# A change to a kernel

A Trainium2 kernel in raw Bass for eight cores. Each change is traced through the code before it is run; then its result is given, and at the end why.

## The inputs

From the reference program:

~~~python
kernel_name = 'mk_sandwich_d1_jaxref_1024_bdba94'
def setup_inputs(seed: int = 0):
    np.random.seed(seed)
    _w = jnp.asarray
    def _L0_attn_setup():
        import jax, jax.numpy as jnp
        import numpy as np
        B, S, H = (8, 2048, 1024)
        key = jax.random.key(seed)
        k1, k2, k3 = jax.random.split(key, 3)
        x = jax.random.normal(k1, (B, S, H), dtype=jnp.float32)
        W_qkv = jax.random.normal(k2, (3 * H, H), dtype=jnp.float32) / np.sqrt(H)
        W_out = jax.random.normal(k3, (H, H), dtype=jnp.float32) / np.sqrt(H)
        return {'x': x, 'W_qkv': W_qkv, 'W_out': W_out}
    _L0_attn_in = _L0_attn_setup()
    def _L0_ffn_setup():
        import jax, jax.numpy as jnp
        import numpy as np
        NUM_EXPERTS = 8
        TOP_K = 2
        key = jax.random.key(seed)
        ks = jax.random.split(key, 4)
        B, S, H, F = (4, 4096, 1024, 4096)
        x = jax.random.normal(ks[0], (B, S, H), dtype=jnp.float32)
        router_w = jax.random.normal(ks[1], (H, NUM_EXPERTS), dtype=jnp.float32) * 0.02
        w1 = jax.random.normal(ks[2], (H, F), dtype=jnp.float32) * 0.02
        b1 = jnp.zeros((F,), dtype=jnp.float32)
        w2 = jax.random.normal(ks[3], (F, H), dtype=jnp.float32) * 0.02
        b2 = jnp.zeros((H,), dtype=jnp.float32)
        return {'x': x, 'router_w': router_w, 'w1': w1, 'b1': b1, 'w2': w2, 'b2': b2}
    _L0_ffn_in = _L0_ffn_setup()
    _d = {
        "L0_attn_x": _L0_attn_in["x"],
        "L0_attn_W_qkv": _L0_attn_in["W_qkv"],
        "L0_attn_W_out": _L0_attn_in["W_out"],
        "L0_ffn_router_w": _L0_ffn_in["router_w"],
        "L0_ffn_w1": _L0_ffn_in["w1"],
        "L0_ffn_b1": _L0_ffn_in["b1"],
        "L0_ffn_w2": _L0_ffn_in["w2"],
        "L0_ffn_b2": _L0_ffn_in["b2"],
    }
    _x0 = _d["L0_attn_x"]
    _d["L0_attn_x"] = jax.random.normal(jax.random.fold_in(jax.random.key(seed), 1), (4, 4096, 1024), dtype=_x0.dtype)
    del _x0
    return _d
~~~

## The kernel

This version passes the check below.

~~~python
import numpy as np
import ml_dtypes
import concourse.bass as bass
import concourse.mybir as mybir
from concourse.bass_utils import run_bass_kernel_spmd
F32 = mybir.dt.float32
BF16 = mybir.dt.bfloat16
AF = mybir.ActivationFunctionType
ALU = mybir.AluOpType
AX = mybir.AxisListType.X
H = 1024
HC = 8
TQ = 2048
NQT = 16
NQG = 4
TKV = 4096
NKT = 32
FF = 4096
NFC = 32
NTP = 16
ENGINES = ("sync", "gpsimd", "vector", "scalar", "tensor")
SEM_OF = {"vector": "vS", "scalar": "sS", "tensor": "tS", "gpsimd": "gS"}
RING = {"sync": ("ySy", 16), "gpsimd": ("yGp", 24)}
SEM_NAMES = (["vS", "sS", "tS", "gS"]
             + [f"ySy{i}" for i in range(16)]
             + [f"yGp{i}" for i in range(24)])
class Queues:
    def __init__(self):
        self.items = {e: [] for e in ENGINES}
        self.count = {n: 0 for n in SEM_NAMES}
        self.issued = {"sync": 0, "gpsimd": 0}
    def put(self, eng, fn, after=(), sig=True):
        name = SEM_OF[eng] if sig else None
        if sig:
            self.count[name] += 1
        self.items[eng].append((tuple(t for t in after if t), fn, name, 1))
        return (name, self.count[name]) if sig else None
    def dma(self, eng, fn, after=()):
        base, size = RING[eng]
        k = self.issued[eng]
        self.issued[eng] += 1
        name = f"{base}{k % size}"
        turn = [(name, self.count[name])] if self.count[name] else []
        self.count[name] += 16
        self.items[eng].append((tuple(t for t in after if t) + tuple(turn),
                                fn, name, 16))
        return (name, self.count[name])
    def now(self, eng):
        n = SEM_OF[eng]
        return (n, self.count[n]) if self.count[n] else None
    def emit(self, block, sems):
        for eng in ENGINES:
            def body(e, items=self.items[eng]):
                seen = {}
                for after, fn, name, inc in items:
                    for s, v in after:
                        if v > seen.get(s, 0):
                            e.wait_ge(sems[s], v)
                            seen[s] = v
                    ins = fn(e)
                    if name is not None:
                        ins.then_inc(sems[name], inc)
            getattr(block, eng)(body)
def build_program():
    nc = bass.Bass("TRN2", target_bir_lowering=False)
    def dram(name, shape, dt, kind="ExternalInput"):
        return nc.dram_tensor(name, shape, dt, kind=kind).ap()
    xo = dram("xo", [TQ, H], F32)
    xr = dram("xr", [TQ, H], F32)
    wq = dram("wq", [H, H], F32)
    wk = dram("wk", [H, H], F32)
    wv = dram("wv", [H, H], F32)
    wo = dram("wo", [H, H], F32)
    w1 = dram("w1", [H, FF], F32)
    w2 = dram("w2", [FF, H], F32)
    b1r = dram("b1r", [128, 32], F32)
    b2t = dram("b2t", [128, H], F32)
    rwr = dram("rwr", [128, 64], F32)
    idb = dram("idb", [128, 128], BF16)
    y = dram("y", [TQ, H], F32, "ExternalOutput")
    qs = dram("qs", [NQT, 128, H], BF16, "Internal")
    x2s = dram("x2s", [NQT, 128, H], F32, "Internal")
    xns = dram("xns", [TQ, H], BF16, "Internal")
    Q = Queues()
    V = lambda fn, after=(), sig=True: Q.put("vector", fn, after, sig)
    A = lambda fn, after=(), sig=True: Q.put("scalar", fn, after, sig)
    G = lambda fn, after=(), sig=True: Q.put("gpsimd", fn, after, sig)
    DS = lambda o, i, after=(): Q.dma(
        "sync", lambda e, o=o, i=i: e.dma_start(o, i), after)
    DG = lambda o, i, after=(): Q.dma(
        "gpsimd", lambda e, o=o, i=i: e.dma_start(o, i), after)
    DT = lambda o, i, after=(): Q.dma(
        "sync", lambda e, o=o, i=i: e.dma_start_transpose(o, i), after)
    def MM(o, l, m, first, last, after=(), sig=False):
        return Q.put("tensor", lambda e, o=o, l=l, m=m, f=first, s=last:
                     e.matmul(o, l, m, start=f, stop=s), after, sig)
    def TP(o, i, after=(), sig=False):
        return Q.put("tensor", lambda e, o=o, i=i:
                     e.transpose(o, i, ident[:, :]), after, sig)
    KB = 1024
    arena = nc.alloc_sbuf_tensor("arena", [128, 212800], mybir.dt.uint8)
    base = nc.sbuf_base - 212800
    def at(name, cols, dt, off):
        return nc.alloc_sbuf_tensor_at(name, [128, cols], dt,
                                       offset=base + off)
    R1, R2 = 0, 64 * KB
    T1, T2, AM, BM = 128 * KB, 144 * KB, 160 * KB, 176 * KB
    ST, QT, SM = 192 * KB, 200 * KB, 204 * KB
    xnT = at("xnT", HC * TKV, BF16, R1)
    w1b = at("w1b", HC * FF, BF16, R1)
    xn = at("xn", NKT * H, BF16, R2)
    w2b = at("w2b", NFC * H, BF16, R2)
    wqb = at("wqb", HC * H, BF16, T1)
    wkb = at("wkb", HC * H, BF16, T2)
    wvb = at("wvb", HC * H, BF16, T1)
    wob = at("wob", HC * H, BF16, T2)
    am = at("am", HC * H, BF16, AM)
    bm = at("bm", HC * H, BF16, AM)
    qst = [at(f"qst{n}", 4 * H, BF16, o)
           for n, o in enumerate((ST, BM, BM + 8 * KB))]
    pb = [at(f"pb{p}", TKV, BF16, T1 + p * 8 * KB) for p in range(2)]
    pT = [at(f"pT{p}", NKT * 128, BF16, T2 + p * 8 * KB) for p in range(2)]
    xf = [at(f"xf{p}", H, F32, BM + p * 4 * KB) for p in range(3)]
    xnb = [at(f"xnb{p}", H, BF16, BM + 12 * KB + p * 2 * KB) for p in range(2)]
    ub = [at(f"ub{p}", H, BF16, ST + p * 2 * KB) for p in range(2)]
    uT = [at(f"uT{p}", H, BF16, ST + 4 * KB + p * 2 * KB) for p in range(2)]
    qt = [at(f"qt{p}", H, BF16, QT + p * 2 * KB) for p in range(2)]
    x2T = [at(f"x2T{p}", HC * 512, BF16, T1 + p * 8 * KB) for p in range(2)]
    h1 = [at("h1a", 16 * 512, BF16, T2), at("h1b", 16 * 512, BF16, AM)]
    x2r = [at(f"x2r{p}", H, F32, BM + p * 4 * KB) for p in range(2)]
    yt = [at(f"yt{p}", H, F32, BM + 8 * KB + p * 4 * KB) for p in range(2)]
    b2b = at("b2b", H, F32, ST)
    small = [SM]
    def sm(name, cols, dt=F32):
        t = at(name, cols, dt, small[0])
        small[0] += (cols * (4 if dt is F32 else 2) + 31) // 32 * 32
        assert small[0] <= 212800
        return t
    ident = sm("ident", 128, BF16)
    eps = sm("eps", 1)
    mhalf = sm("mhalf", 1)
    b1f = sm("b1f", 32)
    rwb = sm("rwb", 64, BF16)
    st = sm("st", 4 * 12)
    mva = sm("mva", 2 * NKT)
    rsa = sm("rsa", NKT)
    nma = sm("nma", NKT)
    nmx = sm("nmx", 8)
    lsm = sm("lsm", 8)
    esm = sm("esm", 8)
    cfs = sm("cfs", 8)
    lws = sm("lws", 8)
    nmi = sm("nmi", 2)
    lsu = sm("lsu", 2)
    lin = sm("lin", 2)
    st1 = sm("st1", 2 * 12)
    st2 = sm("st2", 2 * 12)
    mv1 = sm("mv1", 2 * 2)
    mv2 = sm("mv2", 2 * 2)
    rs1 = sm("rs1", 2)
    rs2 = sm("rs2", 2)
    nm1 = sm("nm1", 2)
    nm2 = sm("nm2", 2)
    rl = sm("rl", 32)
    rmx = sm("rmx", 4)
    rex = sm("rex", 32)
    rsu = sm("rsu", 4)
    rt8 = sm("rt8", 32)
    rw4 = sm("rw4", 8)
    sc = sm("sc", 2 * 4)
    s2 = sm("s2", 2 * 4)
    ve = sm("ve", 2)
    sr = sm("sr", 2)
    pAll = nc.alloc_psum_tensor("pAll", [128, 4096], F32)
    bank = [pAll[:, b * 512:(b + 1) * 512] for b in range(8)]
    pair = [pAll[:, b * 1024:(b + 1) * 1024] for b in range(4)]
    tbank = [pAll[:, b * 512:(b + 1) * 512].bitcast(BF16) for b in range(8)]
    t_eps = V(lambda e: e.memset(eps[:, :], 1e-5))
    t_mh = V(lambda e: e.memset(mhalf[:, :], -0.5))
    t_tab = A(lambda e: e.activation(rex[:, 0:1], eps[:, 0:1], AF.Ln),
              [t_eps])
    t_q, t_k, t_x = [], [[], []], []
    def fetch_x(t, after=()):
        src = xo if t < NQT else xr
        row = (t % NQT) * 128
        t_x.append(DG(xn[:, t * H:(t + 1) * H], src[row:row + 128, :], after))
    t_id = DS(ident[:, :], idb[:, :])
    t_b1 = DS(b1f[:, :], b1r[:, :])
    def fetch_k(c, half):
        row = slice(c * 128, (c + 1) * 128)
        k = slice(half * 512, (half + 1) * 512)
        t_k[half].append(DG(wkb[:, c * H + half * 512:c * H + half * 512 + 512],
                            wk[row, k]))
    for c in range(HC):
        t_q.append(DG(wqb[:, c * H:(c + 1) * H],
                      wq[c * 128:(c + 1) * 128, :]))
        fetch_k(c, c // 4)
        if c == 3:
            for n in range(4):
                fetch_k(n, 1)
    for c in range(4, HC):
        if c == 7:
            fetch_x(1)
        fetch_k(c, 0)
        if c == 4:
            fetch_x(0)
    for t in range(2, NQT):
        fetch_x(t)
    t_xT = [None] * NKT
    def keys(t):
        return xnT[:, t * H:(t + 1) * H].rearrange("p (c k) -> p c k", c=HC)
    def keys4(t, c, n=4):
        return xnT[:, t * H:(t + n) * H].rearrange(
            "p (t c k) -> p c t k", t=n, c=HC)[:, c]
    t_ln = [None] * NKT
    t_rs = {}
    units = [[t] for t in range(12)] + [[t, t + 1] for t in range(12, NKT, 2)]
    def columns(u, buf):
        t = units[u]
        return buf[:, t[0]:t[-1] + 1]
    def moments(u):
        t = units[u]
        return mva[:, 2 * t[0]:2 * t[-1] + 2].rearrange("p (t k) -> p t k",
                                                        k=2)
    def stats_x(u):
        agg = []
        for t in units[u]:
            s = (t % 4) * 12
            xt = xn[:, t * H:(t + 1) * H]
            a = V(lambda e, s=s, xt=xt: e.bn_stats(st[:, s:s + 6],
                                                   xt[:, 0:512]), [t_x[t]])
            b = V(lambda e, s=s, xt=xt: e.bn_stats(st[:, s + 6:s + 12],
                                                   xt[:, 512:1024]))
            agg.append(V(lambda e, s=s, t=t: e.bn_aggr(
                mva[:, 2 * t:2 * t + 2], st[:, s:s + 12]), [a, b]))
        mv, r = moments(u), columns(u, rsa)
        a = A(lambda e: e.activation(r, mv[:, :, 1], AF.Ln, bias=eps[:, 0:1]),
              agg + [t_eps])
        t_rs[u] = A(lambda e: e.activation(r, r, AF.Exp, scale=-0.5), [a])
    def apply_x(u):
        mv, r, m = moments(u), columns(u, rsa), columns(u, nma)
        a = V(lambda e: e.scalar_tensor_tensor(m, mv[:, :, 0], -1.0, r,
                                               ALU.mult, ALU.mult), [t_rs[u]])
        for t in units[u]:
            xt = xn[:, t * H:(t + 1) * H]
            t_ln[t] = V(lambda e, xt=xt, t=t: e.tensor_scalar(
                xt, xt, rsa[:, t:t + 1], nma[:, t:t + 1], ALU.mult, ALU.add),
                [a])
            if t >= NTP:
                t_xT[t] = DT(keys(t), xt, [t_ln[t]])
    units_done = [0]
    applied = [0]
    def norm_apply():
        if applied[0] < units_done[0]:
            apply_x(applied[0])
            applied[0] += 1
    def norm_next():
        u = units_done[0]
        stats_x(u)
        if applied[0] < u:
            norm_apply()
        units_done[0] += 1
    free = {}
    def transpose_x(t):
        b = 6 + t % 2
        for j in range(HC):
            tok = TP(tbank[b][:, j * 128:(j + 1) * 128],
                     xn[:, t * H + j * 128:t * H + (j + 1) * 128],
                     [t_ln[t], t_id, free[b]] if j == 0 else (), j == HC - 1)
        dst = keys(t)
        src = tbank[b].rearrange("p (c t) -> p c t", c=HC)
        t_xT[t] = free[b] = A(lambda e: e.copy(dst, src), [tok])
    t_am = [[None] * HC, [None] * HC]
    part = [at(f"part{i}", 512, F32, R2 + 32 * KB + i * 2 * KB)
            for i in range(HC)]
    rest = [at(f"rest{i}", 512, F32, R2 + 48 * KB + i * 2 * KB)
            for i in range(4)]
    t_part = [None] * HC
    def am_step(i, half, c, b, first, last, aft):
        return MM(bank[b], wqb[:, c * H + i * 128:c * H + (i + 1) * 128],
                  wkb[:, c * H + half * 512:c * H + (half + 1) * 512],
                  first, last, aft, last)
    def scaled(eng, o, b, tok):
        if eng == "act":
            return A(lambda e: e.mul(o, bank[b], 0.03125), [tok])
        return V(lambda e: e.tensor_scalar(o, bank[b], 0.03125, None,
                                           ALU.mult), [tok])
    def am_cols(i, half):
        return am[:, i * H + half * 512:i * H + (half + 1) * 512]
    for c in range(4):
        for i in range(HC):
            tok = am_step(i, 0, c, i, c == 0, c == 3,
                          [t_q[c], t_k[0][c]] if i == 0 else ())
            if c == 3:
                t_part[i] = free[i] = scaled("dve" if i % 2 else "act",
                                             part[i][:, :], i, tok)
    for rows in (range(4), range(4, HC)):
        for c in range(4):
            for i in rows:
                aft = [t_k[1][c]] if i == 0 else []
                if c == 0:
                    aft.append(free[i])
                am_step(i, 1, c, i, c == 0, False, aft)
    for c in range(4, HC):
        for i in range(HC):
            tok = am_step(i, 1, c, i, False, c == HC - 1,
                          [t_q[c], t_k[1][c]] if i == 0 else ())
            if c == HC - 1:
                t_am[1][i] = free[i] = scaled("dve" if i % 2 else "act",
                                              am_cols(i, 1), i, tok)
    norm_next()
    last_bank = (0, 1, 2, 3, 4, 5, 7, 6)
    t_last = [None] * HC
    def last_step(i, c):
        aft = [t_k[0][c]] if i == 0 else []
        if c == 4:
            aft.append(free[last_bank[i]])
        t_last[i] = am_step(i, 0, c, last_bank[i], c == 4, c == HC - 1, aft)
    def last_out(i):
        b, o, p = last_bank[i], am_cols(i, 0), part[i][:, :]
        if i % 2 == 0:
            t_am[0][i] = free[b] = V(lambda e: e.scalar_tensor_tensor(
                o, bank[b], 0.03125, p, ALU.mult, ALU.add),
                [t_last[i], t_part[i]])
        else:
            r = rest[i // 2][:, :]
            free[b] = scaled("act", r, b, t_last[i])
            t_am[0][i] = G(lambda e: e.tensor_tensor(o, r, p, ALU.add),
                           [free[b], t_part[i]])
    for c in range(4, 7):
        for i in range(7):
            last_step(i, c)
    norm_apply()
    transpose_x(0)
    norm_next()
    for i in range(7):
        last_step(i, 7)
        if i == 0:
            last_out(0)
            norm_apply()
    for c in range(4, HC):
        last_step(7, c)
    t_amm = t_last[7]
    for i in (1, 6, 3, 2, 5, 4, 7):
        last_out(i)
    t_v, t_o = [], []
    for c in range(0, HC, 2):
        t_v.append(DG(
            wvb[:, c * H:(c + 2) * H].rearrange("p (c o) -> p c o", c=2),
            wv[c * 128:(c + 2) * 128, :].rearrange("(c p) o -> p c o", p=128),
            [t_amm]))
        t_o.append(DG(
            wob[:, c * H:(c + 2) * H].rearrange("p (c o) -> p c o", c=2),
            wo[c * 128:(c + 2) * 128, :].rearrange("(c p) o -> p c o", p=128),
            [t_amm]))
    for t in range(NQT, NKT):
        fetch_x(t, t_am[0] if t == NQT else ())
    t_rw = DG(rwb[:, :], rwr[:, :])
    t_qt, t_s = {}, {}
    def load_q(i):
        t_qt[i] = DS(qt[i % 2][:, :], qs[i],
                     [t_qs[i], t_s.get((i - 2, 3))])
    t_qs = [None] * NQT
    rot = [0]
    def next_free():
        b = rot[0] % 6
        rot[0] += 1
        return b
    def q_part(g, j, b, t0, n):
        for i in range(HC):
            aft = []
            if i == 0:
                aft = t_xT[4 * g + t0:4 * g + t0 + n]
                if t0 == 0:
                    aft.append(free[b])
            if g == 0 and t0 == 0 and j % 4 == 0:
                aft.append(t_am[j // 4][i])
            tok = MM(bank[b][:, t0 * 128:(t0 + n) * 128],
                     am[:, i * H + j * 128:i * H + (j + 1) * 128],
                     keys4(4 * g + t0, i, n),
                     i == 0, i == HC - 1, aft, i == HC - 1)
        return tok
    def q_out(g, j, b, tok, toks):
        o = qst[g % 3][:, :].rearrange("p (k j t) -> p k j t", k=4,
                                       j=HC)[:, :, j]
        s = bank[b].rearrange("p (k t) -> p k t", k=4)
        war = t_qs[4 * (g - 3)] if g >= 3 else None
        free[b] = A(lambda e: e.copy(o, s), [tok, war])
        toks.append(free[b])
    t_qo = []
    def store_q(g):
        d = DS(qs[4 * g:4 * g + 4].rearrange("k p f -> p k f"),
               qst[g % 3][:, :].rearrange("p (k f) -> p k f", k=4), t_qo[g])
        for k in range(4):
            t_qs[4 * g + k] = d
    t_bm = []
    def form_b(n):
        hc, half = n // 2, n % 2
        b = next_free()
        for c in range(HC):
            aft = [free[b]] if c == 0 else []
            if n == 0:
                aft += [t_v[c // 2], t_o[c // 2]]
            tok = MM(bank[b], wvb[:, c * H + hc * 128:c * H + (hc + 1) * 128],
                     wob[:, c * H + half * 512:c * H + (half + 1) * 512],
                     c == 0, c == HC - 1, aft, c == HC - 1)
        o = bm[:, hc * H + half * 512:hc * H + (half + 1) * 512]
        free[b] = A(lambda e: e.copy(o, bank[b]), [tok])
        t_bm.append(free[b])
    norm_at = {1: (0, 2, 5, 7), 3: (6,)}
    for g in range(NQG):
        toks = []
        if g == 0:
            first = [(4, 0), (5, 1), (6, 3), (7, 2), (0, 4), (1, 5)]
            for j, b in first[:2]:
                q_part(0, j, b, 0, 1)
            transpose_x(1)
            for j, b in first[2:4]:
                q_part(0, j, b, 0, 1)
            norm_next()
            norm_next()
            norm_apply()
            for j, b in first[:4]:
                q_part(0, j, b, 1, 1)
            q_part(0, 0, 4, 0, 2)
            transpose_x(2)
            q_part(0, 1, 5, 0, 2)
            transpose_x(3)
            norm_next()
            for j, b in first:
                q_part(0, j, b, 2, 1)
            norm_next()
            done = []
            for n, (j, b) in enumerate(first):
                done.append((j, b, q_part(0, j, b, 3, 1)))
                if n == 1:
                    q_out(0, *done[0], toks)
                    q_out(0, *done[1], toks)
                    norm_next()
                    transpose_x(4)
            norm_next()
            transpose_x(5)
            for d in done[2:4]:
                q_out(0, *d, toks)
            done.append((2, 0, q_part(0, 2, 0, 0, 4)))
            transpose_x(6)
            norm_next()
            q_part(0, 3, 1, 0, 2)
            transpose_x(7)
            done.append((3, 1, q_part(0, 3, 1, 2, 2)))
            for d in done[4:]:
                q_out(0, *d, toks)
            norm_next()
            rot[0] = 2
        if g == 2:
            norm_apply()
        for j in range(HC if g else 0):
            if j in norm_at.get(g, ()):
                norm_next()
            b = next_free()
            q_out(g, j, b, q_part(g, j, b, 0, 4), toks)
            if g < 3 and j in (0, 2, 4, 6):
                transpose_x(4 * (g + 1) + j // 2)
        t_qo.append(toks)
        if g == 0:
            store_q(0)
        if g == 1:
            load_q(0)
            load_q(1)
    rot[0] = 2
    for n in range(16):
        if n in (1, 3, 6, 8, 11, 13, 15):
            norm_next()
        form_b(n)
    norm_apply()
    t_bmm = Q.now("tensor")
    for g in (3, 1, 2):
        store_q(g)
    t_xf = {}
    t_exp, t_cf, t_resc, t_pT = {}, {}, {}, {}
    t_rows = []
    t_ctx, t_ub, t_uT, t_out = {}, {}, {}, {}
    t_x2, t_x2s, t_xnb, t_xns = {}, {}, {}, {}
    t_rstd = {}
    pair_free = {p: [free[2 * p], free[2 * p + 1]] for p in range(4)}
    out_free = []
    def load_x(i):
        t_xf[i] = DG(xf[i % 3][:, :], xo[i * 128:(i + 1) * 128, :],
                     [t_x2s.get(i - 3), t_xnb.get(i - 3), t_qs[4], t_qs[8]])
    def scores(i, c, pr=None):
        p = i % 2
        wide = i == NQT - 1 and c == 2
        if pr is None:
            pr = 3 if wide else c % 2
        aft = [t_qt[i]] + (out_free if wide else pair_free[pr])
        if i == 0:
            aft = aft + t_xT[8 * c:8 * c + 8]
        for j in range(HC):
            for hf in range(2):
                k = c * 1024 + hf * 512
                tok = MM(bank[2 * pr + hf], qt[p][:, j * 128:(j + 1) * 128],
                         keys4(k // 128, j),
                         j == 0, j == HC - 1,
                         aft if j == 0 and hf == 0 else (),
                         j == HC - 1 and hf == 1)
        t_s[(i, c)] = tok
        n = nmx[:, p * 4 + c:p * 4 + c + 1]
        mx = V(lambda e: e.tensor_reduce(n, pair[pr], AX, ALU.max,
                                         negate=True),
               [tok, t_cf.get(i - 2)])
        o = pb[p][:, c * 1024:(c + 1) * 1024]
        l = lsm[:, p * 4 + c:p * 4 + c + 1]
        t_exp[(i, c)] = A(
            lambda e: e.activation(o, pair[pr], AF.Exp, bias=n, accum_out=l),
            [mx, t_bmm, t_cf.get(i - 2), t_pT.get(i - 2)])
        pair_free[pr] = [t_exp[(i, c)]]
        if wide:
            out_free[:] = [t_exp[(i, c)]]
    def softmax_tail(i):
        p = i % 2
        sl = slice(p * 4, p * 4 + 4)
        nm_, l_, e_, c_, w_ = (x[:, sl] for x in (nmx, lsm, esm, cfs, lws))
        mi, su, li = (x[:, p:p + 1] for x in (nmi, lsu, lin))
        a = V(lambda e: e.tensor_reduce(mi, nm_, AX, ALU.min),
              [t_exp[(i, 3)]])
        a = A(lambda e: e.activation(e_, nm_, AF.Exp, bias=mi, scale=-1.0),
              [a])
        a = V(lambda e: e.tensor_tensor(w_, e_, l_, ALU.mult), [a])
        a = V(lambda e: e.reduce_sum(su, w_, axis=AX), [a])
        a = V(lambda e: e.reciprocal(li, su), [a])
        t_cf[i] = V(lambda e: e.tensor_scalar(c_, e_, li, None, ALU.mult),
                    [a])
    def rescale(i):
        p = i % 2
        t_resc[i] = []
        for c in range(4):
            o = pb[p][:, c * 1024:(c + 1) * 1024]
            t_resc[i].append(V(lambda e, o=o, c=c: e.tensor_scalar(
                o, o, cfs[:, p * 4 + c:p * 4 + c + 1], None, ALU.mult),
                [t_cf[i]]))
    def transpose_p(i):
        p = i % 2
        t_pT[i] = DT(pT[p][:, :].rearrange("p (b q) -> p b q", q=128),
                     pb[p][:, :], t_resc[i] + [t_ctx.get(i - 2), t_bmm])
    def context(i):
        p = i % 2
        for kb in range(NKT):
            for hf in range(2):
                aft = []
                if hf == 0 and kb == 0:
                    aft = [t_pT[i], t_ub.get(i - 1)]
                    if i == 0:
                        aft += pair_free[2]
                tok = MM(bank[4 + hf], pT[p][:, kb * 128:(kb + 1) * 128],
                         xn[:, kb * H + hf * 512:kb * H + (hf + 1) * 512],
                         kb == 0, kb == NKT - 1, aft,
                         hf == 1 and (kb == NKT - 1 or
                                      i == NQT - 1 and kb % 4 == 3))
                if i == NQT - 1 and hf == 1 and kb % 4 == 3:
                    t_rows.append(tok)
        t_ctx[i] = tok
    def copy_u(i):
        o = ub[i % 2][:, :]
        t_ub[i] = A(lambda e: e.copy(o, pair[2]),
                    [t_ctx[i], t_uT.get(i - 2), t_qs[NQT - 1]])
    def transpose_u(i):
        p = i % 2
        t_uT[i] = DT(uT[p][:, :].rearrange("p (b q) -> p b q", q=128),
                     ub[p][:, :], [t_ub[i], t_out.get(i - 2)])
    def out_proj(i):
        p = i % 2
        for j in range(HC):
            for hf in range(2):
                aft = []
                if j == 0 and hf == 0:
                    aft = [t_uT[i]] + out_free
                    if i == 0:
                        aft += t_bm
                tok = MM(bank[6 + hf], uT[p][:, j * 128:(j + 1) * 128],
                         bm[:, j * H + hf * 512:j * H + (hf + 1) * 512],
                         j == 0, j == HC - 1, aft, j == HC - 1 and hf == 1)
        t_out[i] = tok
    def rstd_gp(i, mv, r, after):
        p = i % 2
        a = V(lambda e: e.tensor_scalar(ve[:, p:p + 1],
                                        mv[:, 2 * p + 1:2 * p + 2], 1e-5,
                                        None, ALU.add), after)
        return G(lambda e: e.tensor_tensor(r, ve[:, p:p + 1], mhalf[:, :],
                                           ALU.pow), [a, t_mh])
    def norm_small(i, src, stt, mv, rs, nm, after):
        p = i % 2
        s = p * 12
        a = V(lambda e: e.bn_stats(stt[:, s:s + 6], src[:, 0:512]), after)
        b = V(lambda e: e.bn_stats(stt[:, s + 6:s + 12], src[:, 512:1024]))
        a = V(lambda e: e.bn_aggr(mv[:, 2 * p:2 * p + 2], stt[:, s:s + 12]),
              [a, b])
        r = rs[:, p:p + 1]
        if i >= NQT - 3:
            a = rstd_gp(i, mv, r, [a])
        else:
            a = A(lambda e: e.activation(r, mv[:, 2 * p + 1:2 * p + 2], AF.Ln,
                                         bias=eps[:, 0:1]), [a])
            a = A(lambda e: e.activation(r, r, AF.Exp, scale=-0.5), [a])
        return V(lambda e: e.scalar_tensor_tensor(
            nm[:, p:p + 1], mv[:, 2 * p:2 * p + 1], -1.0, r,
            ALU.mult, ALU.mult), [a])
    def finish_a(i):
        p = i % 2
        x = xf[i % 3][:, :]
        a = norm_small(i, pair[3], st1, mv1, rs1, nm1, [t_out[i]])
        if i >= NQT - 3:
            a = V(lambda e: e.tensor_scalar(x, x, nm1[:, p:p + 1], None,
                                            ALU.add), [a, t_xf[i]])
        else:
            a = A(lambda e: e.activation(x, x, AF.Identity,
                                         bias=nm1[:, p:p + 1]),
                  [a, t_xf[i]])
        t_x2[i] = V(lambda e: e.scalar_tensor_tensor(
            x, pair[3], rs1[:, p:p + 1], x, ALU.mult, ALU.add), [a])
        out_free[:] = [t_x2[i]]
        t_x2s[i] = DG(x2s[i], x, [t_x2[i]])
    def finish_b(i):
        p = i % 2
        x = xf[i % 3][:, :]
        o = xnb[p][:, :]
        a = norm_small(i, x, st2, mv2, rs2, nm2, [t_x2[i]])
        if i >= NQT - 3:
            t_xnb[i] = V(lambda e: e.tensor_scalar(
                o, x, rs2[:, p:p + 1], nm2[:, p:p + 1], ALU.mult, ALU.add),
                [a, t_xns.get(i - 2)])
        else:
            t_xnb[i] = A(lambda e: e.activation(
                o, x, AF.Identity, bias=nm2[:, p:p + 1],
                scale=rs2[:, p:p + 1]), [a, t_xns.get(i - 2)])
        t_xns[i] = DG(xns[i * 128:(i + 1) * 128, :], o, [t_xnb[i]])
    t_x2T, t_w1, t_w2, t_f1 = {}, [], [], {}
    def load_x2T(g):
        war = [t_pT[NQT - 2 + g]] + t_w2[5:6] if g < 2 else [t_f1[(g - 2, NFC - 1)]]
        t_x2T[g] = DT(x2T[g % 2][:, :].rearrange("p (c t) -> p c t", t=512),
                      xns[g * 512:(g + 1) * 512, :],
                      [t_xns[4 * g + k] for k in range(4)] + war)
    def load_w1(n, after):
        t_w1.append(DG(
            w1b[:, n * 4096:(n + 1) * 4096].rearrange(
                "p (c f) -> p c f", c=HC),
            w1[:, n * 512:(n + 1) * 512].rearrange("(c p) f -> p c f", p=128),
            [t_s[(NQT - 1, n // 2)], after]))
    def load_w2():
        for n in range(8):
            t_w2.append(DG(
                w2b[:, n * 4 * H:(n + 1) * 4 * H].rearrange(
                    "p (c o) -> p c o", c=4),
                w2[n * 512:(n + 1) * 512, :].rearrange("(c p) o -> p c o",
                                                       p=128),
                [t_rows[n]]))
    load_x(0)
    load_x(1)
    scores(0, 0, 0)
    scores(0, 1, 1)
    scores(0, 2, 3)
    scores(1, 0, 2)
    scores(0, 3, 0)
    load_q(2)
    load_x(2)
    softmax_tail(0)
    rescale(0)
    transpose_p(0)
    scores(1, 1, 1)
    scores(1, 2, 3)
    scores(1, 3, 2)
    out_free[:] = pair_free[3]
    softmax_tail(1)
    rescale(1)
    scores(2, 0)
    scores(2, 1)
    context(0)
    transpose_p(1)
    for i in range(1, NQT - 3):
        copy_u(i - 1)
        transpose_u(i - 1)
        if i > 1:
            scores(i + 1, 0)
            scores(i + 1, 1)
        scores(i + 1, 2)
        if i == 1:
            scores(i + 1, 3)
        out_proj(i - 1)
        finish_a(i - 1)
        if i > 1:
            scores(i + 1, 3)
        load_q(i + 2)
        finish_b(i - 1)
        load_x(i + 2)
        softmax_tail(i + 1)
        rescale(i + 1)
        context(i)
        transpose_p(i + 1)
    t_h1, t_f2, t_y, t_ys, t_x2r, t_s2 = ({} for _ in range(6))
    f_free = {}
    o_free = {}
    t_b2 = None
    slot = [0]
    def next_bank():
        b = slot[0] % 4
        slot[0] += 1
        return b
    def ffn1(g, fc):
        b = next_bank()
        aft = [f_free[b], t_w1[fc // 4], t_x2T[g]]
        for j in range(HC):
            f = fc // 4 * 4096 + j * 512 + fc % 4 * 128
            tok = MM(bank[b], w1b[:, f:f + 128],
                     x2T[g % 2][:, j * 512:(j + 1) * 512],
                     j == 0, j == HC - 1, aft if j == 0 else (), j == HC - 1)
        t_f1[(g, fc)] = tok
        return lambda: gelu(g, fc, b, tok)
    def gelu(g, fc, b, tok):
        o = h1[fc // 16][:, (fc % 16) * 512:(fc % 16 + 1) * 512]
        war = []
        if g == 0:
            war = [t_ctx[NQT - 2] if fc < 8 else t_ctx[NQT - 1]
                   if fc < 16 else t_out[NQT - 1]]
        f_free[b] = t_h1[(g, fc)] = A(
            lambda e: e.activation(o, bank[b], AF.Gelu_apprx_tanh,
                                   bias=b1f[:, fc:fc + 1]),
            [tok, t_b1] + war)
    def router(g):
        q = g % 2
        b = next_bank()
        for k in range(4):
            for j in range(HC):
                tok = MM(bank[b][:, k * 8:(k + 1) * 8],
                         x2T[q][:, j * 512 + k * 128:j * 512 + (k + 1) * 128],
                         rwb[:, j * 8:(j + 1) * 8], j == 0, j == HC - 1,
                         [f_free[b], t_rw] if k == 0 and j == 0 else (),
                         k == 3 and j == HC - 1)
        v4 = lambda x: x.rearrange("p (t k) -> p t k", k=8)
        wide = lambda x: x.unsqueeze(2).to_broadcast([128, 4, 8])
        lg, ex = v4(rl[:, :]), v4(rex[:, :])
        a = V(lambda e: e.tensor_reduce(rmx[:, :], v4(bank[b][:, 0:32]), AX,
                                        ALU.max), [tok, t_s2.get(g - 1)])
        a = V(lambda e: e.tensor_tensor(lg, v4(bank[b][:, 0:32]),
                                        wide(rmx[:, :]), ALU.subtract), [a])
        f_free[b] = a
        a = A(lambda e: e.activation(rex[:, :], rl[:, :], AF.Exp),
              [a, t_tab])
        a = V(lambda e: e.tensor_reduce(rsu[:, :], ex, AX, ALU.add), [a])
        a = V(lambda e: e.reciprocal(rsu[:, :], rsu[:, :]), [a])
        a = V(lambda e: e.tensor_tensor(lg, ex, wide(rsu[:, :]), ALU.mult),
              [a])
        tops = []
        for k in range(4):
            tops.append(V(lambda e, k=k: e.max(rt8[:, k * 8:(k + 1) * 8],
                                               rl[:, k * 8:(k + 1) * 8]), [a]))
        t8 = v4(rt8[:, :])
        a = V(lambda e: e.tensor_tensor(rsu[:, :], t8[:, :, 0], t8[:, :, 1],
                                        ALU.add), tops)
        a = V(lambda e: e.reciprocal(rsu[:, :], rsu[:, :]), [a])
        a0 = V(lambda e: e.tensor_tensor(rw4[:, 0:4], t8[:, :, 0], rsu[:, :],
                                         ALU.mult), [a])
        a1 = V(lambda e: e.tensor_tensor(rw4[:, 4:8], t8[:, :, 1], rsu[:, :],
                                         ALU.mult), [a])
        s = sc[:, q * 4:(q + 1) * 4]
        z = s2[:, q * 4:(q + 1) * 4]
        a = V(lambda e: e.tensor_tensor(s, rw4[:, 0:4], rw4[:, 4:8], ALU.add),
              [a0, a1])
        t_s2[g] = V(lambda e: e.tensor_tensor(z, s, s, ALU.mult), [a])
    def ffn2_part(g, k, pr, fc, hf):
        aft = [t_h1[(g, fc)]]
        if g == 0:
            aft.append(t_w2[fc // 4])
        if fc == 0:
            aft.append(o_free.get(pr))
            if pr < 2:
                aft += [f_free[2 * pr], f_free[2 * pr + 1]]
        l = h1[fc // 16][:, (fc % 16) * 512 + k * 128:
                         (fc % 16) * 512 + (k + 1) * 128]
        return MM(bank[2 * pr + hf], l,
                  w2b[:, fc * H + hf * 512:fc * H + (hf + 1) * 512],
                  fc == 0, fc == NFC - 1, aft, fc == NFC - 1)
    def ffn2(g, ks, fcs=range(NFC)):
        for fc in fcs:
            for k in ks:
                pr = pair_of(g, k)
                for hf in range(2):
                    t_f2[(4 * g + k, hf)] = ffn2_part(g, k, pr, fc, hf)
    def pair_of(g, k):
        return k if g == 0 else 2 + k % 2
    def ffn2_last(cuts, banks):
        pieces = []
        for c0, c1, b in zip(cuts[:-1], cuts[1:], banks):
            o = bank[b][:, 0:c1 - c0]
            for fc in range(NFC):
                f = (fc % 16) * 512 + 384
                tok = MM(o, h1[fc // 16][:, f:f + 128],
                         w2b[:, fc * H + c0:fc * H + c1],
                         fc == 0, fc == NFC - 1,
                         [t_h1[(3, fc)], o_free[b // 2]], fc == NFC - 1)
            pieces.append((slice(c0, c1), o, tok))
        return pieces
    def load_x2r(t):
        war = [t_y.get(t - 2)]
        if t < 2:
            war += [t_x2s[13 + x] for x in range(3)] + [t_xnb[15]]
        t_x2r[t] = DG(x2r[t % 2][:, :], x2s[t], war + [t_x2s[t]])
    def finish_y(g, k, pr, pieces=None):
        t = 4 * g + k
        p = t % 2
        x, o = x2r[p], yt[p]
        sd, s, w = st1, p * 12, 512
        if pieces:
            sd, s, w = st, 0, 256
        parts = pieces or [(slice(0, 1024), pair[pr], t_f2[(t, 1)])]
        war = [t_x2s[15], t_xns[15], t_xns[14]] if t < 2 else t_ys[t - 2]
        st_done = []
        for c, acc, done in parts:
            a = V(lambda e, c=c, acc=acc: e.tensor_tensor(
                o[:, c], acc, b2b[:, c], ALU.add), [done, t_b2] + war)
            for h in range(c.start // w, c.stop // w):
                st_done.append(V(lambda e, h=h: e.bn_stats(
                    sd[:, s + 6 * h:s + 6 * h + 6],
                    o[:, h * w:(h + 1) * w]), [a]))
        o_free[pr] = a
        if pr < 2:
            f_free[2 * pr] = f_free[2 * pr + 1] = a
        a = V(lambda e: e.bn_aggr(mv1[:, 2 * p:2 * p + 2],
                                  sd[:, s:s + 6 * H // w]), st_done)
        a0 = a
        mean, var = mv1[:, 2 * p:2 * p + 1], mv1[:, 2 * p + 1:2 * p + 2]
        q = (g % 2) * 4 + k
        v_, r_, n_ = (x_[:, p:p + 1] for x_ in (ve, sr, nm1))
        a = V(lambda e: e.tensor_scalar(v_, var, s2[:, q:q + 1], 1e-5,
                                        ALU.mult, ALU.add), [a, t_s2[g]])
        a = G(lambda e: e.tensor_tensor(rs1[:, p:p + 1], v_, mhalf[:, :],
                                        ALU.pow), [a, t_mh])
        centred = []
        if pieces:
            centred = [V(lambda e, c=c: e.tensor_scalar(
                o[:, c], o[:, c], mean, None, ALU.subtract), [a0])
                for c in (slice(0, 512), slice(512, 1024))]
        a = V(lambda e: e.tensor_scalar(r_, rs1[:, p:p + 1], sc[:, q:q + 1],
                                        None, ALU.mult), [a])
        if not centred:
            t_n = V(lambda e: e.scalar_tensor_tensor(
                n_, mean, -1.0, r_, ALU.mult, ALU.mult), [a])
            a = A(lambda e: e.activation(x[:, :], x[:, :], AF.Identity,
                                         bias=n_), [t_n, t_x2r[t]])
        t_ys[t] = []
        for c, acc, done in parts:
            t_y[t] = V(lambda e, c=c: e.scalar_tensor_tensor(
                o[:, c], o[:, c], r_, x[:, c], ALU.mult, ALU.add),
                [a, t_x2r[t]] + centred)
            t_ys[t].append(DS(y[t * 128:(t + 1) * 128, c], o[:, c],
                              [t_y[t]]))
    e = NQT - 1
    copy_u(e - 3)
    transpose_u(e - 3)
    load_q(e)
    for c in range(4):
        scores(e - 1, c)
    softmax_tail(e - 1)
    rescale(e - 1)
    transpose_p(e - 1)
    load_x2T(0)
    for c in range(4):
        scores(e, c)
    f_free = {b: t_exp[(e, 3)] for b in range(4)}
    softmax_tail(e)
    rescale(e)
    context(e - 2)
    copy_u(e - 2)
    transpose_u(e - 2)
    transpose_p(e)
    for n in range(2):
        load_w1(n, t_pT[e - 1])
    out_proj(e - 3)
    finish_a(e - 3)
    finish_b(e - 3)
    for n in range(2, 8):
        load_w1(n, t_pT[e])
    context(e - 1)
    copy_u(e - 1)
    transpose_u(e - 1)
    out_proj(e - 2)
    finish_a(e - 2)
    finish_b(e - 2)
    load_x(e)
    for fc in range(6):
        ffn1(0, fc)()
    context(NQT - 1)
    load_w2()
    copy_u(NQT - 1)
    transpose_u(NQT - 1)
    out_proj(NQT - 2)
    finish_a(NQT - 2)
    finish_b(NQT - 2)
    for fc in range(6, 16):
        ffn1(0, fc)()
    held = [ffn1(0, fc) for fc in (16, 17, 18)]
    out_proj(NQT - 1)
    for h in held:
        h()
    finish_a(NQT - 1)
    finish_b(NQT - 1)
    t_b2 = DS(b2b[:, :], b2t[:, :], [t_out[NQT - 1], t_uT[NQT - 1]])
    o_free = {2: t_ub[NQT - 1], 3: t_x2[NQT - 1]}
    for g in range(4):
        if g + 1 < 4:
            load_x2T(g + 1)
        when = 29 if g == 0 else 22
        for fc in range(19 if g == 0 else 0, when):
            ffn1(g, fc)()
            if g == 1 and fc in (3, 7):
                finish_y(0, 2 + fc // 4, 2 + fc // 4)
        router(g)
        for fc in range(when, NFC):
            ffn1(g, fc)()
        load_x2r(4 * g)
        load_x2r(4 * g + 1)
        if g == 0:
            ffn2(0, (2, 3, 0, 1), range(24))
            for k in range(4):
                ffn2(0, (k,), range(24, NFC))
            for k in range(2):
                finish_y(0, k, k)
                load_x2r(k + 2)
            continue
        for k in range(4):
            pr = pair_of(g, k)
            if g == 3 and k == 3:
                finish_y(g, k, pr, ffn2_last((0, 512, 768, 1024), (6, 7, 4)))
            else:
                ffn2(g, (k,))
                finish_y(g, k, pr)
            if k < 2:
                load_x2r(4 * g + k + 2)
    ends = [(n, v) for n, v in Q.count.items() if n[0] == "y" and v]
    Q.put("sync", lambda e: e.nop(), ends, sig=False)
    sems = {n: nc.alloc_semaphore(n) for n in SEM_NAMES}
    with nc.Block("init") as b0:
        for n, eng in enumerate(ENGINES):
            def clear(e, own=SEM_NAMES[n::len(ENGINES)]):
                for s in own:
                    e.sem_clear(sems[s])
            getattr(b0, eng)(clear)
    with nc.Block() as block:
        Q.emit(block, sems)
    return nc
def _prep_inputs(L0_attn_x, L0_attn_W_qkv, L0_attn_W_out, L0_ffn_router_w,
                 L0_ffn_w1, L0_ffn_b1, L0_ffn_w2, L0_ffn_b2):
    f32 = np.float32
    x = np.ascontiguousarray(np.asarray(L0_attn_x, dtype=f32))
    Wqkv = np.asarray(L0_attn_W_qkv, dtype=f32)
    Wout = np.asarray(L0_attn_W_out, dtype=f32)
    rw = np.asarray(L0_ffn_router_w, dtype=f32)
    w1 = np.ascontiguousarray(np.asarray(L0_ffn_w1, dtype=f32))
    w2 = np.ascontiguousarray(np.asarray(L0_ffn_w2, dtype=f32))
    b1 = np.asarray(L0_ffn_b1, dtype=f32)
    b2 = np.asarray(L0_ffn_b2, dtype=f32)
    wq_ = np.ascontiguousarray(Wqkv[0::3, :])
    wk_ = np.ascontiguousarray(Wqkv[1::3, :])
    wv_ = np.ascontiguousarray(Wqkv[2::3, :])
    wo_ = np.ascontiguousarray(Wout.T)
    b1r = np.ascontiguousarray(b1.reshape(32, 128).T)
    b2t = np.ascontiguousarray(np.broadcast_to(b2, (128, H)))
    rwr = np.ascontiguousarray(rw.reshape(8, 128, 8).transpose(1, 0, 2)
                               .reshape(128, 64))
    idb = np.eye(128, dtype=ml_dtypes.bfloat16)
    shared = dict(wq=wq_, wk=wk_, wv=wv_, wo=wo_, w1=w1, w2=w2,
                  b1r=b1r, b2t=b2t, rwr=rwr, idb=idb)
    in_maps = []
    for c in range(8):
        b, h = c // 2, c % 2
        m = dict(shared)
        m["xo"] = np.ascontiguousarray(x[b, h * TQ:(h + 1) * TQ, :])
        m["xr"] = np.ascontiguousarray(x[b, (1 - h) * TQ:(2 - h) * TQ, :])
        in_maps.append(m)
    return in_maps
def kernel(L0_attn_x, L0_attn_W_qkv, L0_attn_W_out, L0_ffn_router_w,
           L0_ffn_w1, L0_ffn_b1, L0_ffn_w2, L0_ffn_b2):
    in_maps = _prep_inputs(L0_attn_x, L0_attn_W_qkv, L0_attn_W_out,
                           L0_ffn_router_w, L0_ffn_w1, L0_ffn_b1,
                           L0_ffn_w2, L0_ffn_b2)
    nc = build_program()
    res = run_bass_kernel_spmd(nc, in_maps, core_ids=list(range(8)))
    out = np.empty((4, 4096, 1024), dtype=np.float32)
    for c in range(8):
        b, h = c // 2, c % 2
        out[b, h * TQ:(h + 1) * TQ, :] = res.results[c]["y"]
    return out
~~~

## The check

Each version is built for the chip and then run in the instruction-level simulator with its race detector on. The run must end, and the outputs must be finite and agree with the reference within bounds. A version can fail by a data race, a semaphore race, a deadlock, NaN or inf, wrong values, a read of memory that it has not written, or a refusal by the build. The simulator fills memory that was never written with NaN and refuses most reads of bytes that still belong to an earlier tile.

## Change 1, to the kernel above

~~~diff
--- before.py
+++ after.py
@@ -261,20 +261,30 @@
             norm_apply()
         units_done[0] += 1
     free = {}
-    def transpose_x(t):
+    t_half = {}
+    def transpose_x(t, halves=False):
         b = 6 + t % 2
+        toks = []
         for j in range(HC):
             tok = TP(tbank[b][:, j * 128:(j + 1) * 128],
                      xn[:, t * H + j * 128:t * H + (j + 1) * 128],
-                     [t_ln[t], t_id, free[b]] if j == 0 else (), j == HC - 1)
+                     [t_ln[t], t_id, free[b]] if j == 0 else (),
+                     j == HC - 1 or halves and j == 3)
+            toks.append(tok)
         dst = keys(t)
         src = tbank[b].rearrange("p (c t) -> p c t", c=HC)
-        t_xT[t] = free[b] = A(lambda e: e.copy(dst, src), [tok])
+        if halves:
+            t_half[t] = A(lambda e: e.copy(dst[:, 0:4], src[:, 0:4]),
+                          [toks[3]])
+            t_xT[t] = free[b] = A(lambda e: e.copy(dst[:, 4:8], src[:, 4:8]),
+                                  [tok])
+        else:
+            t_xT[t] = free[b] = A(lambda e: e.copy(dst, src), [tok])
     t_am = [[None] * HC, [None] * HC]
     part = [at(f"part{i}", 512, F32, R2 + 32 * KB + i * 2 * KB)
             for i in range(HC)]
     rest = [at(f"rest{i}", 512, F32, R2 + 48 * KB + i * 2 * KB)
-            for i in range(4)]
+            for i in range(5)]
     t_part = [None] * HC
     def am_step(i, half, c, b, first, last, aft):
         return MM(bank[b], wqb[:, c * H + i * 128:c * H + (i + 1) * 128],
@@ -318,12 +328,12 @@
         t_last[i] = am_step(i, 0, c, last_bank[i], c == 4, c == HC - 1, aft)
     def last_out(i):
         b, o, p = last_bank[i], am_cols(i, 0), part[i][:, :]
-        if i % 2 == 0:
+        if i in (0, 2, 6):
             t_am[0][i] = free[b] = V(lambda e: e.scalar_tensor_tensor(
                 o, bank[b], 0.03125, p, ALU.mult, ALU.add),
                 [t_last[i], t_part[i]])
         else:
-            r = rest[i // 2][:, :]
+            r = rest[i // 2 if i % 2 else 4][:, :]
             free[b] = scaled("act", r, b, t_last[i])
             t_am[0][i] = G(lambda e: e.tensor_tensor(o, r, p, ALU.add),
                            [free[b], t_part[i]])
@@ -369,10 +379,13 @@
     def q_part(g, j, b, t0, n):
         for i in range(HC):
             aft = []
+            rows = range(4 * g + t0, 4 * g + t0 + n)
             if i == 0:
-                aft = t_xT[4 * g + t0:4 * g + t0 + n]
+                aft = [t_half.get(t, t_xT[t]) for t in rows]
                 if t0 == 0:
                     aft.append(free[b])
+            elif i == 4:
+                aft = [t_xT[t] for t in rows if t in t_half]
             if g == 0 and t0 == 0 and j % 4 == 0:
                 aft.append(t_am[j // 4][i])
             tok = MM(bank[b][:, t0 * 128:(t0 + n) * 128],
@@ -414,7 +427,7 @@
             first = [(4, 0), (5, 1), (6, 3), (7, 2), (0, 4), (1, 5)]
             for j, b in first[:2]:
                 q_part(0, j, b, 0, 1)
-            transpose_x(1)
+            transpose_x(1, True)
             for j, b in first[2:4]:
                 q_part(0, j, b, 0, 1)
             norm_next()
@@ -446,7 +459,7 @@
             transpose_x(6)
             norm_next()
             q_part(0, 3, 1, 0, 2)
-            transpose_x(7)
+            transpose_x(7, True)
             done.append((3, 1, q_part(0, 3, 1, 2, 2)))
             for d in done[4:]:
                 q_out(0, *d, toks)
~~~

### Trace

1. The hunks, in order.
- Hunk 1: `transpose_x` gains `halves`. With it the transpose j == 3 also signals `tS`, and the ScalarE copy is split: `dst[:, 0:4]` waits on `toks[3]` (token `t_half[t]`), `dst[:, 4:8]` waits on the last transpose. Touches `tbank[6 + t % 2]`, `xnT`, `tS`, `sS`. `rest` grows to 5 buffers, the new one at `R2 + 56 KB`.
- Hunk 2: `last_out(4)` moves from the VectorE path to ScalarE `scaled` plus a GpSimd add, through `rest[4]`. Touches bank `last_bank[4]` = 4, `part[4]`, `am_cols(4, 0)`, `sS`, `gS`.
- Hunk 3: `q_part` waits on `t_half` at i == 0 and on `t_xT` at i == 4 for halved tiles.
- Hunks 4 and 5: `transpose_x(1, True)` and `transpose_x(7, True)`, both bank 7.

2. PSUM layout of the split. For t = 1, `b = 6 + 1 % 2` = 7; for t = 7 also 7. `tbank[7]` is `pAll[:, 3584:4096].bitcast(BF16)`, 1024 bf16 columns, 2048 bytes per partition: exactly one bank. Transpose j writes columns `j * 128:(j + 1) * 128` on all 128 partitions, bytes 256j to 256j + 255. So j = 0..3 fill bytes 0..1023 and j = 4..7 fill bytes 1024..2047 of the same bank. `src[:, 0:4]` reads bytes 0..1023 on all four quadrants; `src[:, 4:8]` reads the rest. Shapes [128, 4, 128] match `dst[:, 0:4]`, both bf16, PSUM read and SBUF write on ScalarE, which is legal.

3. Waits for t = 1, by hand. Call the `tS` count before the transposes n. TP j=0 waits on `t_ln[1]`, `t_id`, `free[7]`. The signal expression `j == HC - 1 or halves and j == 3` is true at j = 3 (token n+1) and j = 7 (token n+2). `toks[3]` = ("tS", n+1), `tok` = ("tS", n+2). The `after` argument for j = 4, 5, 6, 7 is `()`, by `if j == 0 else ()`. The first copy waits for `tS >= n+1` only.

4. Is the first copy's data complete? The Trainium skill, page "TensorE: Matmul & The Clock Gate", states that matmuls start and end in program order, and a transpose is a matmul in transpose mode. The increment on j = 3 therefore covers j = 0..2 too, and the bytes read are written. The byte-level read-after-write is closed by `[toks[3]]`.

5. Is the first copy kept apart from transposes j = 4..7? They follow j = 3 on the tensor queue with no wait. The copy is released at `tS` = n+1 and increments `sS` on completion, but no tensor instruction waits on `t_half[1]` until `q_part(0, 4, 0, 1, 1)`, several blocks later. Nothing makes the copy wait for n+2 either: earlier ScalarE items in the queue (`transpose_x(0)`'s copy, the `scaled` calls of `last_out`) wait on earlier `tS` values, so `seen["tS"]` is below n+1 there. The ScalarE read of bank 7 bytes 0..1023 and the TensorE writes of bank 7 bytes 1024..2047 are unordered, on the same quadrants. The Trainium skill, page "PSUM — Partial Sum Buffer", says two engines on one bank and quadrant collide even at disjoint columns, that colliding reads mostly get wrong data, and that guarding goes by bank, not by address. This is a PSUM bank conflict, present in the dependency graph whatever the timing.

6. The same for t = 7. TP j=0 waits on `free[7]`, the copy of `transpose_x(5)`. j = 3 signals, the half copy starts, j = 4..7 write bank 7 with no wait. `t_half[7]` is first awaited in `q_part(0, 3, b, 0, 4)`-style calls of g = 1, rows 4..7; corrected: g = 1, first call j = 0. That is after the writes. A second instance of the same conflict.

7. `free[7]` after the split is the second copy. The next writer, `transpose_x(3)`, waits on it. Is the first copy covered? Both copies increment `sS`; the PSUM page gives the ScalarE queue as strict FIFO, and the count m+1 is reached only with both increments in, since each earlier ScalarE item adds exactly one. The reuse of bank 7 is guarded.

8. `q_part` waits. `keys4(t, i, n)` selects chunk c = i, so i = 0..3 read what the first copy wrote, i = 4..7 what the second wrote. Call `q_part(0, 4, 0, 1, 1)`: rows = [1]; i = 0 waits `t_half[1]`, i = 4 waits `t_xT[1]`. Call `q_part(0, 4, 0, 0, 1)`: rows = [0], not in `t_half`, i = 0 waits `t_xT[0]`, i = 4 gets an empty list and then `t_am[1][4]` is appended. Call `q_part(1, 0, b, 0, 4)`: rows 4..7; i = 0 waits `t_xT[4..6]`, `t_half[7]`, `free[b]`; i = 4 waits `t_xT[7]`. `t_half.get(t, t_xT[t])` indexes a list of 32, always valid. `scores(0, 0)` still waits `t_xT[0:8]`. These reads of `xnT` are ordered.

9. `rest[4]`. Address `R2 + 48 KB + 8 KB` = 64 + 56 = 120 KB, 2 KB long. `xn` tile t lies at R2 + 2t KB, so this aliases tile 28. `rest[0..3]` alias tiles 24..27, `part` tiles 16..23. Indices: i = 1, 3, 5, 7 give 0, 1, 2, 3; i = 4 gives 4; no sharing. Writer: `scaled("act", r, 4, t_last[4])`; reader: the GpSimd add, waiting on `free[4]` and `t_part[4]`. `part[4]` was written by ScalarE in the first loop. The next writer of these bytes is `fetch_x(28)`, on the gpsimd queue after `fetch_x(16, t_am[0])`, whose wait list includes `t_am[0][4]`, now a `gS` token; the queue's wait holds all later issues. Closed by `t_am[0] if t == NQT else ()`.

10. Bank 4 and `am`. `t_last[4]` is the c = 7 matmul with `sig` set. The neighbours on TensorE write banks 5, 7, 6, not 4. Bank 4 is next written in `q_part(0, 0, 4, 0, 2)`, which waits `free[4]`, now the ScalarE token, and appends `t_am[0][i]` for each i since j % 4 == 0. GpSimd operands `o`, `r`, `p` are all SBUF; f32 inputs, bf16 output, five adds on separate columns.

11. Deadlock? The gpsimd order becomes adds for i = 1, 3, 5, 4, 7, each waiting on ScalarE tokens that depend on `t_last`, which depend on weight DMAs issued earlier. The half copy waits on transposes needing `t_ln[1]` and `free[7]` from `last_out(6)`, all queued earlier. No cycle appears.

12. Weighing. Space, shapes, `rest[4]` and the `q_part` waits close. The open item is step 5: the ScalarE half copy out of bank 7 is unordered with transposes j = 4..7 into the same bank, first at `transpose_x(1, True)`, again at t = 7. The bytes are disjoint, so a detector working purely by address would let it through with correct values; one that follows banks reports it early in the run. The forecast is a data race by PSUM bank conflict.

Verdict before the run: it fails with a data race (chance of passing: 14 in 100).

### Result

The version failed with a data race.

~~~text
PsumBankConflict: PSUM bank conflict (core 0): Activation READ(pAll) and the earlier PE WRITE(pAll) both use PSUM bank 7, partitions 0-31, and nothing orders them: the earlier instruction is PE instruction #160 and engine Activation is only synchronized with PE instructions through #156.
Prior Instruction I-3563 :  PE Matmult out=[dt.bfloat16@pAll_set+8064:[[8192, 128], [1, 128]]] in=[dt.bfloat16@ident_80_set:[[128, 128], [1, 128]], dt.bfloat16@xn_45_set+1920:[[32768, 128], [1, 128]]] start_tensor_calc=True stop_tensor_calc=True is_transpose=True tile_size=(128, 128) tile_position=(0, 0)  update:S[tS]++1
Current Instruction I-2431 : ACT TensorCopy out=[dt.bfloat16@xnT_43_set+1024:[[32768, 128], [1, 512]]] in=[dt.bfloat16@pAll_set+7168:[[8192, 128], [1, 512]]]  update:S[sS]++1
~~~

## Trying a fix

Step 5 found this fault: the Activation read at pAll+7168 is the half copy of tile 1, and PE #160 at +8064 is transpose j = 7, beyond #156, the signalled j = 3. Waiting on `tok` must guard bank 7, also for tile 7, and keeps both half copies.

~~~diff
--- before.py
+++ after.py
@@ -276,5 +276,5 @@
         if halves:
             t_half[t] = A(lambda e: e.copy(dst[:, 0:4], src[:, 0:4]),
-                          [toks[3]])
+                          [tok])
             t_xT[t] = free[b] = A(lambda e: e.copy(dst[:, 4:8], src[:, 4:8]),
                                   [tok])
~~~

Both half copies now follow transpose j = 7, and `free[7]` already holds the next bank writer behind both, so bank 7 is handed over whole at tiles 1 and 7. `q_part` can still begin on the first half. The extra `tS` signal at j = 3 stays counted and harmless, and no cycle is added. What remains is a hidden fault in the `rest[4]` path, whose aliasing and waits appear closed. Chance of passing: 93 in 100.

The patched version passed the check.

The run confirms that ordering the first half copy after `tok` is enough for the simulator; the patched version was not run on a chip. The patch cures the fault for both halved tiles and gives up the overlap of that copy with transposes j = 4..7. The signal at j == 3 and `toks` no longer serve any wait. Putting j = 4..7 in another free bank could keep the overlap. No run tested the `rest[4]` hunk alone.

## Why change 1 failed

The deciding rule is in the message and in the Trainium skill, page "PSUM — Partial Sum Buffer", which agree: two engines must be ordered per bank and quadrant, not per address. Before the change, the single copy waited on `[tok]`, the last transpose, and that protected the bank. By that page, a chip whose accesses overlap raises `PSUM_COLLISION`, status 1004, and the read mostly returns wrong data (not run).

The trace in hindsight. The forecast was right. Step 5 decided it, on step 2's one-bank layout and step 3's empty waits for j = 4..7. Step 6's "`q_part(0, 3, b, 0, 4)`-style calls of g = 1" is false: the call is `q_part(1, 0, b, 0, 4)`, as the step's own correction amounts to. Its second conflict, at t = 7, was not reported, and the patched version orders that copy too. The result settles step 12's doubt: the detector follows banks, not addresses alone. `rest[4]`, the bank 4 path and the `q_part` waits stand in the patched version, which passed, so steps 8 to 11 hold in the simulator.

To carry over. When a PSUM evacuation is split so that part of it starts on an earlier matmul's or transpose's semaphore, check whether any TensorE write still to come lands in the same bank and quadrant as the early read with nothing ordering the two; disjoint columns do not make it safe.
